# A change to a kernel

A Trainium2 kernel in raw Bass. Each change is traced through the code before it is run; then its result is given, and at the end why.

## The inputs

The reference program's inputs, by name, type and shape:

~~~text
L0_attn_x: float32 [2, 1024, 128]
L0_attn_nu_log: float32 [64]
L0_attn_theta_log: float32 [64]
L0_attn_gamma_log: float32 [64]
L0_attn_B_re: float32 [64, 128]
L0_attn_B_im: float32 [64, 128]
L0_attn_C_re: float32 [128, 64]
L0_attn_C_im: float32 [128, 64]
L0_attn_D: float32 [128, 128]
L0_ffn_Wr1: float32 [128, 32]
L0_ffn_br1: float32 [32]
L0_ffn_Wr2: float32 [32, 8]
L0_ffn_br2: float32 [8]
L0_ffn_Ws1: float32 [128, 512]
L0_ffn_bs1: float32 [512]
L0_ffn_Ws2: float32 [512, 128]
L0_ffn_bs2: float32 [128]
L0_ffn_We1: float32 [8, 128, 512]
L0_ffn_be1: float32 [8, 512]
L0_ffn_We2: float32 [8, 512, 128]
L0_ffn_be2: float32 [8, 128]
~~~

## The kernel

This version passes the check below. Parts that the changes do not touch are left out, as marked.

~~~python
from contextlib import ExitStack
import concourse.bass as bass
from concourse import mybir
F32 = mybir.dt.float32
BF16 = mybir.dt.bfloat16
I32 = mybir.dt.int32
U32 = mybir.dt.uint32
ALU = mybir.AluOpType
ACT = mybir.ActivationFunctionType
AX = mybir.AxisListType
P = 128
TILES = 16
GROUPS = 4
TG = TILES // GROUPS
GT = TG * P
SEQ_GROUPS = 2
NS = 64
C = 128
I = 512
IC = I // P
E = 8
K = 2
R = 32
TOKENS = TILES * P
# ... lines 25 to 32 stand in the diff
OW2, OB1, OB2, WCOLS = I, 2 * I, 2 * I + IC, 2 * I + IC + C
EPS = 1e-5
TO_INT = 12582912.0
TWO_PI_HI, TWO_PI_LO = 6.28125, 0.0019353071795864769
PI_DOWN = 3.1415925
assert ROUND % RING == 0 and ROUND % AHEAD == 0 and UNITS % RING == 0
def seq_moe_kernel(nc, x, prm, bt, ct, dt, wr1, br1, wr2, br2, shw, bs2, exw, be2, out):
    xn_dram = nc.dram_tensor("xn_rows", [TOKENS, C], F32, kind="Internal").ap()
    y_dram = nc.dram_tensor("y_rows", [K * TOKENS + UNITS * P, C], F32, kind="Internal").ap()
    with ExitStack() as ctx:
        def sb(name, shape, dtype=F32):
            return ctx.enter_context(nc.sbuf_tensor(name, shape, dtype))
        def sem(name):
            return ctx.enter_context(nc.semaphore(name))
        ident = sb("ident", [P, P])
# ... lines 48 to 54 stand in the diff
        step_iota = sb("step_iota", [P, TOKENS // P])
        spare_iota = sb("spare_iota", [P, UNITS])
        rank_iota = sb("rank_iota", [P, E])
        restart = sb("restart", [P, E, BLOCKS])
        euler = sb("euler", [P, 1])
        inv_euler = sb("inv_euler", [P, 1])
        neg_half = sb("neg_half", [P, TG])
        sign = sb("sign", [P, 1])
        half_pi = sb("half_pi", [P, 1])
        prm_s = sb("prm_s", [P, 3])
        bt_s = sb("bt_s", [P, 2, P])
        ct_s = sb("ct_s", [P, 2, C])
        cw = sb("cw", [P, 2, C])
        dt_s = sb("dt_s", [P, C])
        wr1_s = sb("wr1_s", [P, R])
        br1_s = sb("br1_s", [R, 1])
        wr2_s = sb("wr2_s", [R, E])
        br2_s = sb("br2_s", [P, E])
        shw_s = sb("shw_s", [P, OB2])
        bs2_s = sb("bs2_s", [P, C])
        exw_s = sb("exw_s", [P, E * WCOLS])
        pw = sb("pw", [P, 5])
# ... lines 77 to 79 left out
        turns = sb("turns", [P, 2, FINE + COARSE + 1])
        pause = sb("pause", [P, 1])
        cos = sb("cos", [P, GT])
        sin = sb("sin", [P, GT])
        cos_t = sb("cos_t", [P, GT])
        sin_t = sb("sin_t", [P, GT])
        carry = sb("carry", [P, P])
        fine, coarse = turns[:, :, 0:FINE], turns[:, :, FINE:]
        xs = sb("xs", [P, TILES, C])
# ... lines 89 to 101 stand in the diff
        h1 = sb("h1", [R, TOKENS])
        lg = sb("lg", [P, TILES, E])
        lmax = sb("lmax", [P, TILES])
        gates = sb("gates", [P, TILES, E])
        rest = sb("rest", [P, TILES, E])
        pick = sb("pick", [P, TILES, E])
        gsum = sb("gsum", [P, TILES])
        ginv = sb("ginv", [P, TILES])
        top = sb("top", [P, K, TILES])
        key = sb("key", [P, TILES])
        wk = sb("wk", [P, K, TILES])
        wtmp = sb("wtmp", [P, 3, TILES])
# ... lines 114 to 118 left out
        units_to = sb("units_to", [P, E])
# ... lines 120 to 124 left out
        pu = sb("pu", [P, BLOCKS])
        pr = sb("pr", [P, BLOCKS])
        in_row = sb("in_row", [P, BLOCKS, P], BF16)
        in_unit = sb("in_unit", [P, BLOCKS, UNITS], BF16)
        from_who = sb("from_who", [P, BLOCKS, 2, UNITS], BF16)
        inv = sb("inv", [P, 2, UNITS])
        spare = sb("spare", [P, UNITS])
        dest = sb("dest", [P, UNITS])
        dest_u = sb("dest_u", [P, UNITS], U32)
# ... lines 134 to 140 stand in the diff
        xgt = sb("xgt", [P, RING, P])
        he = sb("he", [P, RING, IC, P])
        ys = sb("ys", [P, RING, C])
        yk = [t[:].rearrange("p g (i c) -> p (g i) c", c=C) for t in (t1, t2)]
        bank = [ctx.enter_context(nc.psum_tensor(f"bank{i}", [P, GT], F32)) for i in range(8)]
# ... lines 146 to 162 stand in the diff
        scattered = [sem(f"scattered{b}") for b in range(RING)]
        turned_x, xgt_made, s1_done, h_made, s2_done, ys_made, w_set = (
            sem(n) for n in ("turned_x", "xgt_made", "s1_done", "h_made", "s2_done", "ys_made", "w_set"))
        ld_y = [sem(f"ld_y{g}") for g in range(GROUPS)]
        summed, stored = sem("summed"), sem("stored")
        CONSTS = 22
        y_view = y_dram[0:K * TOKENS, :].rearrange("(k i p) c -> p k i c", k=K, p=P)
        x_view = x.rearrange("b (i p) c -> p (b i) c", p=P)
        out_view = out.rearrange("b (i p) c -> p (b i) c", p=P)
        xn_view = xn_dram.rearrange("(i p) c -> p i c", p=P)
        def tiles(g):
            return slice(TG * g, TG * g + TG)
        def toks(g):
            return slice(GT * g, GT * g + GT)
        block = ctx.enter_context(nc.Block())
        @block.sync
        def _(sp):
            sp.dma_start(prm_s[:], prm).then_inc(ld_prm, 16)
            for g in range(GROUPS):
                sp.dma_start(xs[:, tiles(g), :], x_view[:, tiles(g), :]).then_inc(ld_x[g], 16)
                if g == 0:
                    sp.dma_start(bt_s[:], bt).then_inc(ld_b, 16)
            sp.dma_start(ct_s[:], ct).then_inc(ld_c, 16)
            sp.dma_start(dt_s[:], dt).then_inc(ld_c, 16)
            sp.dma_start(wr1_s[:], wr1).then_inc(ld_r, 16)
            sp.dma_start(br1_s[:], br1).then_inc(ld_r, 16)
            sp.dma_start(wr2_s[:], wr2).then_inc(ld_r, 16)
            sp.dma_start(br2_s[:], br2.broadcast_to([P, E])).then_inc(ld_r, 16)
            sp.dma_start(bs2_s[:], bs2.broadcast_to([P, C])).then_inc(ld_sh, 16)
            sp.dma_start(shw_s[:], shw).then_inc(ld_sh, 16)
            ex = exw_s[:].rearrange("p (e w) -> p e w", e=E)
# ... lines 194 to 200 stand in the diff
            for g in range(GROUPS):
                for k in range(K):
                    sp.dma_start(yk[k][:, tiles(g), :], y_view[:, k, tiles(g), :]).then_inc(ld_y[g], 16)
            for g in range(GROUPS):
                sp.wait_ge(summed, TG * (g + 1))
                sp.dma_start(out_view[:, tiles(g), :], acc[:, tiles(g), :]).then_inc(stored, 16)
            sp.wait_ge(stored, 16 * GROUPS)
            sp.wait_ge(xn_stored, 16 * GROUPS)
        @block.gpsimd
        def _(pool):
            pool.memset(euler[:], 2.718281828459045).then_inc(cst, 1)
            pool.memset(inv_euler[:], 0.36787944117144233).then_inc(cst, 1)
            pool.memset(neg_half[:], -0.5).then_inc(cst, 1)
            pool.memset(half_pi[:], 1.5707963267948966).then_inc(cst, 1)
            pool.iota(steps[:, 0:FINE], [[1, FINE]], base=1, channel_multiplier=0,
                      allow_small_or_imprecise_dtypes=True).then_inc(cst, 1)
            pool.iota(steps[:, FINE:], [[FINE, COARSE + 1]], base=0, channel_multiplier=0,
                      allow_small_or_imprecise_dtypes=True).then_inc(cst, 1)
            pool.wait_ge(ld_prm, 16)
            pool.wait_ge(cst, 4)
            pool.tensor_tensor(pw[:, 0:1], euler[:], prm_s[:, 1:2], ALU.pow).then_inc(powed, 1)
            pool.tensor_tensor(pw[:, 1:2], euler[:], prm_s[:, 0:1], ALU.pow).then_inc(powed, 1)
            pool.tensor_tensor(pw[:, 3:4], euler[:], prm_s[:, 2:3], ALU.pow).then_inc(powed, 1)
            pool.wait_ge(powed, 3)
            pool.tensor_tensor(pw[:, 2:3], inv_euler[:], pw[:, 1:2], ALU.pow).then_inc(powed, 1)
            pool.memset(ident[:], 0.0).then_inc(cst, 1)
            pool.wait_ge(cst, 7)
            pool.affine_select(out=ident[:], in_=ident[:], compare_op=ALU.not_equal, fill=1.0, base=0,
                               pattern=[[-1, P]], channel_multiplier=1).then_inc(cst, 1)
# ... lines 230 to 238 stand in the diff
            def start_acc(g):
                if g == 0:
                    pool.wait_ge(ld_sh, 32)
# ... lines 242 to 248 stand in the diff
                               pattern=[[-1, P]], channel_multiplier=1).then_inc(cst, 1)
# ... lines 250 to 264 stand in the diff
                               pattern=[[1, P]], channel_multiplier=-1).then_inc(cst, 1)
            for t, n, step, base, cm in (
                (row_iota, P, 1, 0, 0), (unit_iota, UNITS + 2, 1, 0, 0), (block_iota, BLOCKS, 1, 1, 0),
                (part_iota, 1, 1, 0, 1), (step_iota, TOKENS // P, P, 0, 0),
                (spare_iota, UNITS, P, K * TOKENS + P, 1), (rank_iota, E, -1, E, 0),
            ):
                pool.iota(t[:], [[step, n]], base=base, channel_multiplier=cm,
                          allow_small_or_imprecise_dtypes=True).then_inc(cst, 1)
# ... lines 273 to 288 stand in the diff
            def gather(u):
                b = u % AHEAD
                if u == 0:
                    pool.wait_ge(idx_made, 2)
                    pool.wait_ge(xn_stored, 16 * GROUPS)
                if u >= AHEAD:
                    pool.wait_ge(turned_x, u - AHEAD + 1)
                pool.indirect_dma_start(xg[:, b, :], None, xn_dram,
# ... lines 297 to 302 left out
            for u in range(UNITS + AHEAD):
                if u < UNITS:
                    gather(u)
                if u >= AHEAD:
                    scatter(u - AHEAD)
        @block.scalar
        def _(act):
            act.wait_ge(angled, 1)
# ... lines 311 to 350 stand in the diff
                    if c % 2 == 0:
                        act.wait_ge(s1_done, u * 2 + c // 2 + 1)
                    act.activation(he[:, b, c, :], HU[b][c // 2][:, c % 2 * P:c % 2 * P + P], ACT.Silu,
                                   bias=wring[:, b, OB1 + c:OB1 + c + 1]).then_inc(h_made, 1)
            for u in range(ROUND):
                unit(u, u)
            with act.Fori(1, ROUNDS) as r:
                for n in range(ROUND):
                    unit(r * ROUND + n, n)
# ... lines 360 to 362 left out
        def _(v):
            links = [0]
            def link(ins):
                links[0] += 1
                ins.then_inc(dve, 1)
                v.wait_ge(dve, links[0])
            def stats(n, g, src, signal):
                for i in range(TG * g, TG * g + TG):
                    ins = v.bn_stats(bn[:, n, i, :], src[:, i, :])
                link(ins)
                for i in range(TG * g, TG * g + TG):
# ... lines 374 to 383 stand in the diff
            link(v.tensor_scalar(ang[:, 0:1].bitcast(U32), pw[:, 0:1].bitcast(U32), 0xFFFFF000, None, ALU.bitwise_and))
            v.tensor_scalar(ang[:, 2:3], pw[:, 0:1], 0.15915494309189535, None, ALU.mult)
            link(v.tensor_tensor(ang[:, 1:2], pw[:, 0:1], ang[:, 0:1], ALU.subtract))
            v.wait_ge(cst, 6)
            v.tensor_scalar(angs[:, 0, :], steps[:], ang[:, 0:1], None, ALU.mult)
            link(v.tensor_scalar(angs[:, 1, :], steps[:], ang[:, 2:3], TO_INT, ALU.mult, ALU.add))
            link(v.tensor_scalar(angs[:, 1, :], angs[:, 1, :], TO_INT, None, ALU.subtract))
            link(v.scalar_tensor_tensor(angs[:, 0, :], angs[:, 1, :], -TWO_PI_HI, angs[:, 0, :], ALU.mult, ALU.add))
            link(v.scalar_tensor_tensor(angs[:, 0, :], angs[:, 1, :], -TWO_PI_LO, angs[:, 0, :], ALU.mult, ALU.add))
            link(v.scalar_tensor_tensor(angs[:, 0, :], steps[:], ang[:, 1:2], angs[:, 0, :], ALU.mult, ALU.add))
            link(v.tensor_scalar(angs[:, 2, :], angs[:, 0, :], PI_DOWN, -PI_DOWN, ALU.min, ALU.max))
# ... lines 395 to 458 stand in the diff
            v.wait_ge(ld_r, 64)
            link(v.tensor_tensor(lg[:], lgp, br2_s[:, None, :].broadcast_to(wide), ALU.add))
# ... lines 461 to 469 stand in the diff
                link(v.tensor_reduce(top[:, k, :], left[:], AX.X, ALU.max))
                link(v.tensor_tensor(pick[:], left[:], top[:, k, :, None].broadcast_to(wide), ALU.is_equal))
                link(v.tensor_tensor(pick[:], pick[:], rank_iota[:, None, :].broadcast_to(wide), ALU.mult))
                link(v.tensor_reduce(key[:], pick[:], AX.X, ALU.max))
                ins = v.tensor_tensor(chosen[:, k, :, :], pick[:], key[:, :, None].broadcast_to(wide), ALU.is_equal)
                if k == 0:
                    link(ins)
                    link(v.scalar_tensor_tensor(rest[:], chosen[:, 0, :, :], -2.0, gates[:], ALU.mult, ALU.add))
# ... lines 478 to 490 stand in the diff
                                 step_iota[:, None, :].broadcast_to([P, E, 16]), ALU.is_gt))
            link(v.tensor_reduce(units[:], full[:], AX.X, ALU.add))
            link(v.tensor_tensor_scan(units_to[:], ones[:, 0:E], units[:], 0.0, ALU.mult, ALU.add))
            link(v.tensor_tensor(first[:], units_to[:], units[:], ALU.subtract))
            v.tensor_tensor(posn[:], upto[:], tot.rearrange("p (e j) -> p e j", e=E), ALU.subtract)
            link(v.tensor_scalar(first[:], first[:], float(P), None, ALU.mult))
            link(v.tensor_tensor(posn[:], posn[:], first[:, :, None].broadcast_to([P, E, BLOCKS]), ALU.add))
            link(v.tensor_tensor(posn[:], posn[:], ps.rearrange("p (e j) -> p e j", e=E), ALU.add))
            link(v.tensor_tensor(posn[:], posn[:], chosen[:].rearrange("p k i e -> p e (k i)"), ALU.mult))
            link(v.tensor_reduce(pos[:], posn[:].rearrange("p e j -> p j e"), AX.X, ALU.add))
            link(v.tensor_copy(pos_i[:], pos[:]))
            v.tensor_scalar(pu_i[:], pos_i[:], 7, None, ALU.logical_shift_right)
            link(v.tensor_scalar(pr_i[:], pos_i[:], P - 1, None, ALU.bitwise_and))
            v.tensor_copy(pu[:], pu_i[:])
            link(v.tensor_copy(pr[:], pr_i[:]))
            per_unit = [P, BLOCKS, UNITS]
            v.tensor_tensor(in_unit[:], pu[:, :, None].broadcast_to(per_unit),
# ... lines 508 to 530 stand in the diff
            link(v.scalar_tensor_tensor(dest[:], inv[:, 1, :], float(P), inv[:, 0, :], ALU.mult, ALU.add))
            link(v.scalar_tensor_tensor(dest[:], dest[:], -float(P), spare[:], ALU.add, ALU.add))
# ... lines 533 to 538 stand in the diff
                v.wait_ge(turned_x, u + 1)
                v.tensor_copy(xgt[:, b, :], TB[:, 0:P]).then_inc(xgt_made, 1)
            def take_y(u, b, landed):
                v.wait_ge(s2_done, u + 1)
                if landed is not None:
                    v.wait_ge(scattered[b], landed)
                v.tensor_tensor(ys[:, b, :], YB[:, 0:C], wring[:, b, OB2:], ALU.add).then_inc(ys_made, 1)
            regs = [v.alloc_register(f"offset{n}") for n in range(ROUND)]
# ... lines 547 to 561 left out
            v.wait_ge(who_made, 1)
# ... lines 563 to 580 left out
            for g in range(GROUPS):
                v.wait_ge(ld_y[g], 32)
                for k in range(K):
                    for i in range(TG * g, TG * g + TG):
                        ins = v.scalar_tensor_tensor(acc[:, i, :], yk[k][:, i, :], wk[:, k, i:i + 1], acc[:, i, :],
                                                     ALU.mult, ALU.add)
                        if k == K - 1:
                            ins.then_inc(summed, 1)
                    if k == 0:
                        link(v.tensor_copy(pause[:], wk[:, 0, 0:1]))
# ... lines 591 to 600 stand in the diff
                    if g:
                        pe.wait_ge(turned, 2 * (g - 1) + n + 1)
                    pe.matmul(HB[n][:], bt_s[:, n, :], xnt[:, toks(g)], start=True, stop=True).then_inc(bu_done, 1)
            def outputs(g):
                if g:
                    pe.wait_ge(x1_made, g)
                pe.wait_ge(u1_made, g + 1)
# ... lines 608 to 614 stand in the diff
                ins.then_inc(y_done, 1)
            def router(g):
                pe.wait_ge(xn2t_made, g + 1)
                if g:
# ... lines 619 to 665 stand in the diff
                    pe.wait_ge(sh_added, g)
                else:
# ... lines 668 to 693 stand in the diff
                if n:
                    pe.wait_ge(xgt_made, u)
                else:
                    pe.wait_ge(xnt_made, GROUPS)
                pe.transpose(TB[:, 0:P], xg[:, n % AHEAD, :], ident[:]).then_inc(turned_x, 1)
            def up(u, n):
                b = n % RING
                if n == 0:
                    pe.wait_ge(sh_act, IC * GROUPS)
                    pe.wait_ge(sh_added, GROUPS)
                pe.wait_ge(w_set, u + 1)
                pe.wait_ge(xgt_made, u + 1)
                for c in range(IC):
                    ins = pe.matmul(HU[b][c // 2][:, c % 2 * P:c % 2 * P + P], wring[:, b, c * P:c * P + P],
                                    xgt[:, b, :], start=True, stop=True)
                    if c % 2:
                        ins.then_inc(s1_done, 1)
            def down(u, n):
# ... lines 712 to 714 left out
                else:
                    pe.wait_ge(xn2t_made, GROUPS)
                for c in range(IC):
                    pe.wait_ge(h_made, u * IC + c + 1)
                    ins = pe.matmul(YB[:, 0:C], he[:, b, c, :], wring[:, b, OW2 + c * C:OW2 + c * C + C],
                                    start=(c == 0), stop=(c == IC - 1))
                ins.then_inc(s2_done, 1)
# ... lines 722 to 740 left out
def kernel(**inputs):
# ... lines 742 to 770 left out
    shape = a["attn_x"].shape
# ... lines 772 to 775 left out
~~~

## The check

Each version is built for the chip and then run in the instruction-level simulator with its race detector on. The run must end, and the outputs must be finite and agree with the reference within bounds. A version can fail by a data race, a semaphore race, a deadlock, NaN or inf, wrong values, a read of memory that it has not written, or a refusal by the build. The simulator fills memory that was never written with NaN and refuses most reads of bytes that still belong to an earlier tile.

## Change 1, to the kernel above

~~~diff
--- before.py
+++ after.py
@@ -25,8 +25,8 @@
 BLOCKS = K * TILES
 UNITS = K * TOKENS // P + E - 1
 RING = 3
-AHEAD = 6
-ROUND = 6
+AHEAD = 12
+ROUND = 12
 ROUNDS = UNITS // ROUND
 FINE = 32
 COARSE = GT // FINE
@@ -48,7 +48,7 @@
         before = sb("before", [P, P], BF16)
         ones = sb("ones", [P, P], BF16)
         swap = sb("swap", [P, P])
-        row_iota = sb("row_iota", [P, P])
+        row_iota = sb("row_iota", [P, P], BF16)
         unit_iota = sb("unit_iota", [P, UNITS + 2])
         block_iota = sb("block_iota", [P, BLOCKS])
         part_iota = sb("part_iota", [P, 1])
@@ -89,13 +89,12 @@
         xn = sb("xn", [P, TILES, C])
         xnt = sb("xnt", [P, TOKENS])
         x1 = sb("x1", [P, TILES, C])
-        acc = sb("acc", [P, TILES, C])
+        acc = xs
         xn2t = sb("xn2t", [P, TOKENS])
         bn = sb("bn", [P, 2, TILES, 6])
         mv = sb("mv", [P, 2, TILES, 2])
         veps = sb("veps", [P, 2, TILES])
         rstd = sb("rstd", [P, 2, TILES])
-        nmr = sb("nmr", [P, 2, TILES])
         t1 = sb("t1", [P, GROUPS, GT])
         t2 = sb("t2", [P, GROUPS, GT])
         zs = sb("zs", [P, GROUPS, GT])
@@ -134,7 +133,7 @@
         tok_u = sb("tok_u", [P, UNITS], U32)
         past = sb("past", [1, UNITS + 2, E])
         who = sb("who", [1, UNITS + 2])
-        who_i = sb("who_i", [1, ROUND * (ROUNDS + 1) + 2], I32)
+        who_i = sb("who_i", [1, UNITS + 2], I32)
         hs = sb("hs", [P, 2, IC, GT])
         wring = sb("wring", [P, RING, WCOLS])
         xg = sb("xg", [P, AHEAD, C])
@@ -146,17 +145,18 @@
         HB = bank[0:3]
         HU = [(bank[0], bank[7]), (bank[1], bank[6]), (bank[2], bank[5])]
         TB, YB = bank[3], bank[4]
-        YF = bank[5:7]
+        YF = bank[5]
+        RB = bank[6]
         LB = bank[7]
         ld_x = [sem(f"ld_x{g}") for g in range(GROUPS)]
         ld_prm, ld_b, ld_c, ld_r, ld_sh, ld_ex = (sem(n) for n in ("ld_prm", "ld_b", "ld_c", "ld_r", "ld_sh", "ld_ex"))
         cst, powed, sined, angled, tabled, sin_made = (sem(n) for n in ("cst", "powed", "sined", "angled", "tabled", "sin_made"))
-        stats1, rstd1, nmr1, xn1_made, t1_done, xnt_made = (sem(n) for n in ("stats1", "rstd1", "nmr1", "xn1_made", "t1_done", "xnt_made"))
-        bu_done, turned, v_made, scanned, u1_made, u2_made, carried = (sem(n) for n in ("bu_done", "turned", "v_made", "scanned", "u1_made", "u2_made", "carried"))
-        y_done, x1_made, stats2, rstd2, nmr2, xn2_made, t2_done, xn2t_made = (sem(n) for n in ("y_done", "x1_made", "stats2", "rstd2", "nmr2", "xn2_made", "t2_done", "xn2t_made"))
+        stats1, rstd1, xn1_made, t1_done, xnt_made = (sem(n) for n in ("stats1", "rstd1", "xn1_made", "t1_done", "xnt_made"))
+        bu_done, turned, scanned, u1_made, u2_made, carried = (sem(n) for n in ("bu_done", "turned", "scanned", "u1_made", "u2_made", "carried"))
+        y_done, x1_made, stats2, rstd2, xn2_made, t2_done, xn2t_made = (sem(n) for n in ("y_done", "x1_made", "stats2", "rstd2", "xn2_made", "t2_done", "xn2t_made"))
         acc_made, h1_done, h1_made, lg_done, xn_stored = (sem(n) for n in ("acc_made", "h1_done", "h1_made", "lg_done", "xn_stored"))
-        dve, lmaxed, exped, wexp, routed, prefixed, posed, who_made, rows_made, inv_done, idx_made = (
-            sem(n) for n in ("dve", "lmaxed", "exped", "wexp", "routed", "prefixed", "posed", "who_made", "rows_made", "inv_done", "idx_made"))
+        dve, lmaxed, exped, wdiff, routed, prefixed, posed, who_made, rows_made, inv_done, idx_made = (
+            sem(n) for n in ("dve", "lmaxed", "exped", "wdiff", "routed", "prefixed", "posed", "who_made", "rows_made", "inv_done", "idx_made"))
         blocks_made = sem("blocks_made")
         sh1, sh_act, sh2, sh_added = (sem(n) for n in ("sh1", "sh_act", "sh2", "sh_added"))
         gathered = [sem(f"gathered{b}") for b in range(AHEAD)]
@@ -194,7 +194,7 @@
             sp.dma_start(ex[:, :, OB2:], be2.broadcast_to([P, E, C])).then_inc(ld_ex, 16)
             sp.dma_start(ex[:, :, 0:OB2], exw).then_inc(ld_ex, 16)
             for g in range(GROUPS):
-                sp.wait_ge(xn2_made, TG * (g + 1))
+                sp.wait_ge(xn2_made, g + 1)
                 sp.dma_start(xn_view[:, tiles(g), :], xn[:, tiles(g), :]).then_inc(xn_stored, 16)
             for b in range(RING):
                 sp.wait_ge(scattered[b], 16 * (UNITS // RING))
@@ -230,9 +230,6 @@
             def rstd_of(n, g, signal, ready):
                 pool.wait_ge(ready, g + 1)
                 pool.tensor_tensor(rstd[:, n, tiles(g)], veps[:, n, tiles(g)], neg_half[:], ALU.pow).then_inc(signal, 1)
-            def add_v(g):
-                pool.wait_ge(turned, 2 * (g + 1))
-                pool.tensor_tensor(t1[:, g, :], t1[:, g, :], t2[:, g, :], ALU.add).then_inc(v_made, 1)
             def turn_back(g):
                 pool.wait_ge(scanned, g + 1)
                 pool.tensor_tensor(t2[:, g, :], sin[:], zs[:, g, :], ALU.mult).then_inc(u2_made, 1)
@@ -242,7 +239,17 @@
                 pool.wait_ge(x1_made, g + 1)
                 pool.tensor_tensor(acc[:, tiles(g), :], x1[:, tiles(g), :],
                                    bs2_s[:, None, :].broadcast_to([P, TG, C]), ALU.add).then_inc(acc_made, 1)
+            pool.wait_ge(sined, 2)
+            shape = [P, COARSE, FINE]
+            cc, cs = (coarse[:, n, 0:COARSE][:, :, None].broadcast_to(shape) for n in (0, 1))
+            fc, fs = (fine[:, n, None, :].broadcast_to(shape) for n in (0, 1))
+            grid = [t[:].rearrange("p (m j) -> p m j", j=FINE) for t in (sin, sin_t)]
+            pool.tensor_tensor(grid[0], cc, fs, ALU.mult).then_inc(sin_made, 1)
             rstd_of(0, 0, rstd1, stats1)
+            pool.tensor_tensor(grid[1], cs, fc, ALU.mult).then_inc(sin_made, 1)
+            pool.wait_ge(sin_made, 2)
+            pool.tensor_tensor(sin[:], sin[:], sin_t[:], ALU.add).then_inc(sin_made, 1)
+            rstd_of(0, 1, rstd1, stats1)
             pool.memset(swap[:], 0.0).then_inc(cst, 1)
             pool.wait_ge(cst, 9)
             pool.affine_select(out=swap[:], in_=swap[:], compare_op=ALU.not_equal, fill=1.0, base=NS,
@@ -250,15 +257,6 @@
             pool.wait_ge(cst, 10)
             pool.affine_select(out=swap[:], in_=swap[:], compare_op=ALU.not_equal, fill=-1.0, base=-NS,
                                pattern=[[-1, P]], channel_multiplier=1).then_inc(cst, 1)
-            pool.wait_ge(sined, 2)
-            shape = [P, COARSE, FINE]
-            cc, cs = (coarse[:, n, 0:COARSE][:, :, None].broadcast_to(shape) for n in (0, 1))
-            fc, fs = (fine[:, n, None, :].broadcast_to(shape) for n in (0, 1))
-            grid = [t[:].rearrange("p (m j) -> p m j", j=FINE) for t in (sin, sin_t)]
-            pool.tensor_tensor(grid[0], cc, fs, ALU.mult).then_inc(sin_made, 1)
-            pool.tensor_tensor(grid[1], cs, fc, ALU.mult).then_inc(sin_made, 1)
-            pool.wait_ge(sin_made, 2)
-            pool.tensor_tensor(sin[:], sin[:], sin_t[:], ALU.add).then_inc(sin_made, 1)
             pool.memset(ones[:], 1.0).then_inc(cst, 1)
             pool.wait_ge(cst, 12)
             pool.affine_select(out=before[:], in_=ones[:], compare_op=ALU.is_gt, fill=0.0, base=0,
@@ -273,16 +271,14 @@
             pool.memset(restart[:], 1.0).then_inc(cst, 1)
             pool.wait_ge(cst, 21)
             pool.memset(restart[:, :, 0:1], 0.0).then_inc(cst, 1)
-            for k in range(1, GROUPS + 2):
-                if k >= 2:
-                    rstd_of(1, k - 2, rstd2, stats2)
-                if k < GROUPS:
-                    rstd_of(0, k, rstd1, stats1)
-                if k - 1 < GROUPS:
-                    add_v(k - 1)
-                    turn_back(k - 1)
-                if k >= 2:
-                    start_acc(k - 2)
+            for g in range(GROUPS + 1):
+                if g + 2 < GROUPS:
+                    rstd_of(0, g + 2, rstd1, stats1)
+                if g < GROUPS:
+                    turn_back(g)
+                if g:
+                    rstd_of(1, g - 1, rstd2, stats2)
+                    start_acc(g - 1)
             pool.wait_ge(rows_made, 1)
             pool.tensor_tensor(from_who[:, :, 1, :], in_unit[:],
                                block_iota[:, :, None].broadcast_to([P, BLOCKS, UNITS]), ALU.mult).then_inc(blocks_made, 1)
@@ -311,40 +307,40 @@
             act.wait_ge(cst, 4)
             act.activation(turns[:, 1, :], angs[:, 2, :], ACT.Sin).then_inc(sined, 1)
             act.activation(turns[:, 0, :], angs[:, 3, :], ACT.Sin, bias=half_pi[:], scale=-1.0).then_inc(sined, 1)
-            def normalize(n, g, src, ready, signal):
-                act.wait_ge(ready, g + 1)
-                for i in range(TG * g, TG * g + TG):
-                    act.activation(xn[:, i, :], src[:, i, :], ACT.Identity, bias=nmr[:, n, i:i + 1],
-                                   scale=rstd[:, n, i:i + 1]).then_inc(signal, 1)
-            for k in range(GROUPS + 3):
-                if k < GROUPS:
-                    normalize(0, k, xs, nmr1, xn1_made)
-                if 2 <= k < GROUPS + 2:
-                    normalize(1, k - 2, x1, nmr2, xn2_made)
-                if k >= 3:
-                    g = k - 3
-                    act.wait_ge(h1_done, g + 1)
-                    if g == 0:
-                        act.wait_ge(ld_r, 64)
-                    act.activation(h1[:, toks(g)], HB[2][0:R, :], ACT.Relu, bias=br1_s[:]).then_inc(h1_made, 1)
-                if k < GROUPS:
-                    act.wait_ge(t1_done, k + 1)
-                    act.copy(xnt[:, toks(k)], TB[:]).then_inc(xnt_made, 1)
-                if 2 <= k < GROUPS + 2:
-                    act.wait_ge(t2_done, k - 1)
-                    act.copy(xn2t[:, toks(k - 2)], YB[:]).then_inc(xn2t_made, 1)
+            def take_t1(g):
+                act.wait_ge(t1_done, g + 1)
+                act.copy(xnt[:, toks(g)], TB[:]).then_inc(xnt_made, 1)
+            def take_t2(g):
+                act.wait_ge(t2_done, g + 1)
+                act.copy(xn2t[:, toks(g)], YB[:]).then_inc(xn2t_made, 1)
+            def take_router(g):
+                act.wait_ge(h1_done, g + 1)
+                if g == 0:
+                    act.wait_ge(ld_r, 64)
+                act.activation(h1[:, toks(g)], RB[0:R, :], ACT.Relu, bias=br1_s[:]).then_inc(h1_made, 1)
+            def shared_silu(n):
+                g, c = n // IC, n % IC
+                act.wait_ge(sh1, n + 1)
+                if g >= 2:
+                    act.wait_ge(sh2, g - 1)
+                act.activation(hs[:, g % 2, c, :], HB[n % 3][:], ACT.Silu,
+                               bias=shw_s[:, OB1 + c:OB1 + c + 1]).then_inc(sh_act, 1)
+            for g in range(GROUPS):
+                take_t1(g)
+            for g in range(GROUPS):
+                if g == GROUPS - 1:
+                    for n in range(3):
+                        shared_silu(n)
+                take_t2(g)
+                take_router(g)
             act.wait_ge(lmaxed, 1)
             act.activation(gates[:], lg[:], ACT.Exp).then_inc(exped, 1)
-            act.wait_ge(wexp, 1)
-            act.activation(wtmp[:, 1, :], wtmp[:, 0, :], ACT.Exp, scale=0.5).then_inc(exped, 1)
-            for g in range(GROUPS):
-                for c in range(IC):
-                    n = g * IC + c
-                    act.wait_ge(sh1, n + 1)
-                    if g >= 2:
-                        act.wait_ge(sh2, g - 1)
-                    act.activation(hs[:, g % 2, c, :], HB[n % 3][:], ACT.Silu,
-                                   bias=shw_s[:, OB1 + c:OB1 + c + 1]).then_inc(sh_act, 1)
+            for n in range(3, 6):
+                shared_silu(n)
+            act.wait_ge(wdiff, 1)
+            act.activation(wtmp[:, 1, :], wtmp[:, 0, :], ACT.Tanh, scale=0.25).then_inc(exped, 1)
+            for n in range(6, IC * GROUPS):
+                shared_silu(n)
             def unit(u, n):
                 b = n % RING
                 for c in range(IC):
@@ -374,10 +370,12 @@
                     ins = v.bn_aggr(mv[:, n, i, :], bn[:, n, i, :])
                 link(ins)
                 v.tensor_scalar(veps[:, n, tiles(g)], mv[:, n, tiles(g), 1], EPS, None, ALU.add).then_inc(signal, 1)
-            def offset(n, g, ready, signal):
+            def normalize(n, g, src, ready, signal):
                 v.wait_ge(ready, g + 1)
-                v.scalar_tensor_tensor(nmr[:, n, tiles(g)], mv[:, n, tiles(g), 0], -1.0, rstd[:, n, tiles(g)],
-                                       ALU.mult, ALU.mult).then_inc(signal, 1)
+                for i in range(TG * g, TG * g + TG):
+                    ins = v.tensor_scalar(xn[:, i, :], src[:, i, :], mv[:, n, i, 0:1], rstd[:, n, i:i + 1],
+                                          ALU.subtract, ALU.mult)
+                ins.then_inc(signal, 1)
             v.memset(sign[0:NS, :], 1.0)
             v.memset(sign[NS:P, :], -1.0)
             v.wait_ge(powed, 1)
@@ -395,64 +393,67 @@
             v.scalar_tensor_tensor(angs[:, 3, :], angs[:, 2, :], -1.0, angs[:, 2, :], ALU.mult, ALU.max).then_inc(angled, 1)
             v.wait_ge(ld_x[0], 16)
             stats(0, 0, xs, stats1)
-            def rotation():
-                v.wait_ge(sined, 2)
-                shape = [P, COARSE, FINE]
-                cc, cs = (coarse[:, m, 0:COARSE][:, :, None].broadcast_to(shape) for m in (0, 1))
-                fc, fs = (fine[:, m, None, :].broadcast_to(shape) for m in (0, 1))
-                grid = [t[:].rearrange("p (m j) -> p m j", j=FINE) for t in (cos, cos_t)]
-                v.tensor_tensor(grid[0], cc, fc, ALU.mult)
-                link(v.tensor_tensor(grid[1], cs, fs, ALU.mult))
-                link(v.tensor_tensor(cos[:], cos[:], cos_t[:], ALU.subtract))
+            v.wait_ge(sined, 2)
+            shape = [P, COARSE, FINE]
+            cc, cs = (coarse[:, m, 0:COARSE][:, :, None].broadcast_to(shape) for m in (0, 1))
+            fc, fs = (fine[:, m, None, :].broadcast_to(shape) for m in (0, 1))
+            grid = [t[:].rearrange("p (m j) -> p m j", j=FINE) for t in (cos, cos_t)]
+            v.tensor_tensor(grid[0], cc, fc, ALU.mult)
+            link(v.tensor_tensor(grid[1], cs, fs, ALU.mult))
+            normalize(0, 0, xs, rstd1, xn1_made)
+            link(v.tensor_tensor(cos[:], cos[:], cos_t[:], ALU.subtract))
+            v.wait_ge(ld_x[1], 16)
+            stats(0, 1, xs, stats1)
+            v.wait_ge(powed, 4)
+            v.tensor_tensor(pw[:, 4:5], pw[:, 3:4], sign[:], ALU.mult)
+            v.wait_ge(ld_c, 32)
+            v.tensor_scalar(cw[:, 0, :], ct_s[:, 0, :], sign[:], None, ALU.mult).then_inc(tabled, 1)
+            v.tensor_scalar(cw[:, 1, :], ct_s[:, 1, :], -1.0, None, ALU.mult).then_inc(tabled, 1)
+            normalize(0, 1, xs, rstd1, xn1_made)
+            def make_carry():
                 v.wait_ge(cst, 11)
                 link(v.tensor_scalar(carry[:], swap[:], coarse[:, 1, COARSE:COARSE + 1], None, ALU.mult))
-                v.wait_ge(ld_c, 32)
                 v.scalar_tensor_tensor(carry[:], ident[:], coarse[:, 0, COARSE:COARSE + 1], carry[:],
                                        ALU.mult, ALU.add).then_inc(tabled, 1)
-                v.tensor_scalar(cw[:, 0, :], ct_s[:, 0, :], sign[:], None, ALU.mult).then_inc(tabled, 1)
-                v.tensor_scalar(cw[:, 1, :], ct_s[:, 1, :], -1.0, None, ALU.mult).then_inc(tabled, 1)
             def turn(g):
                 v.wait_ge(bu_done, 2 * g + 1)
-                if g == 0:
-                    v.wait_ge(powed, 4)
-                    link(v.tensor_tensor(pw[:, 4:5], pw[:, 3:4], sign[:], ALU.mult))
                 v.scalar_tensor_tensor(t1[:, g, :], HB[0][:], pw[:, 3:4], cos[:], ALU.mult, ALU.mult).then_inc(turned, 1)
                 v.wait_ge(bu_done, 2 * g + 2)
                 if g == 0:
                     v.wait_ge(sin_made, 3)
                 v.scalar_tensor_tensor(t2[:, g, :], HB[1][:], pw[:, 4:5], sin[:], ALU.mult, ALU.mult).then_inc(turned, 1)
             def scan(g):
-                v.wait_ge(v_made, g + 1)
+                link(v.tensor_tensor(t1[:, g, :], t1[:, g, :], t2[:, g, :], ALU.add))
                 start = 0.0
                 if g % SEQ_GROUPS:
                     v.wait_ge(carried, g // SEQ_GROUPS + 1)
-                    start = LB[:, GT - 1:GT]
+                    start = HB[2][:, 0:1]
                 v.tensor_tensor_scan(zs[:, g, :], pw[:, 2:3].broadcast_to([P, GT]), t1[:, g, :], start,
                                      ALU.mult, ALU.add).then_inc(scanned, 1)
                 v.wait_ge(scanned, g + 1)
                 v.tensor_tensor(t1[:, g, :], cos[:], zs[:, g, :], ALU.mult).then_inc(u1_made, 1)
-            for k in range(GROUPS + 2):
-                if k >= 2:
-                    g = k - 2
-                    v.wait_ge(y_done, g + 1)
-                    v.tensor_tensor(x1[:, tiles(g), :], xs[:, tiles(g), :],
-                                    YF[0][:].rearrange("p (i c) -> p i c", c=C), ALU.add).then_inc(x1_made, 1)
-                    v.wait_ge(x1_made, g + 1)
-                    stats(1, g, x1, stats2)
-                if 1 <= k < GROUPS:
-                    v.wait_ge(ld_x[k], 16)
-                    stats(0, k, xs, stats1)
-                if 1 <= k <= GROUPS:
-                    turn(k - 1)
-                if k >= 2:
-                    offset(1, k - 2, rstd2, nmr2)
-                if 1 <= k < GROUPS:
-                    offset(0, k, rstd1, nmr1)
-                if 1 <= k <= GROUPS:
-                    scan(k - 1)
-                if k == 0:
-                    offset(0, 0, rstd1, nmr1)
-                    rotation()
+            def residual(g):
+                v.wait_ge(y_done, g + 1)
+                v.tensor_tensor(x1[:, tiles(g), :], xs[:, tiles(g), :],
+                                YF[:].rearrange("p (i c) -> p i c", c=C), ALU.add).then_inc(x1_made, 1)
+                v.wait_ge(x1_made, g + 1)
+                stats(1, g, x1, stats2)
+            for g in range(GROUPS + 2):
+                if g < GROUPS:
+                    turn(g)
+                    if g + 2 < GROUPS:
+                        v.wait_ge(ld_x[g + 2], 16)
+                        stats(0, g + 2, xs, stats1)
+                if g >= 2:
+                    normalize(1, g - 2, x1, rstd2, xn2_made)
+                if g < GROUPS:
+                    scan(g)
+                    if g == 0:
+                        make_carry()
+                    if g + 2 < GROUPS:
+                        normalize(0, g + 2, xs, rstd1, xn1_made)
+                if 1 <= g <= GROUPS:
+                    residual(g - 1)
             wide = [P, TILES, E]
             v.wait_ge(lg_done, GROUPS)
             lgp = LB[:, 0:TILES * E].rearrange("p (i e) -> p i e", e=E)
@@ -461,9 +462,7 @@
             link(v.tensor_reduce(lmax[:], lg[:], AX.X, ALU.max))
             v.tensor_tensor(lg[:], lg[:], lmax[:, :, None].broadcast_to(wide), ALU.subtract).then_inc(lmaxed, 1)
             v.wait_ge(exped, 1)
-            link(v.tensor_reduce(gsum[:], gates[:], AX.X, ALU.add))
-            link(v.reciprocal(ginv[:], gsum[:]))
-            link(v.tensor_tensor(gates[:], gates[:], ginv[:, :, None].broadcast_to(wide), ALU.mult))
+            v.tensor_reduce(gsum[:], gates[:], AX.X, ALU.add)
             v.wait_ge(cst, CONSTS)
             left = gates
             for k in range(K):
@@ -478,13 +477,11 @@
                     left = rest
                 else:
                     ins.then_inc(routed, 1)
-            v.tensor_tensor(wtmp[:, 0, :], top[:, 1, :], top[:, 0, :], ALU.subtract).then_inc(wexp, 1)
-            v.wait_ge(exped, 2)
-            link(v.tensor_scalar(wtmp[:, 2, :], wtmp[:, 1, :], 1.0, None, ALU.add))
-            link(v.reciprocal(wk[:, 0, :], wtmp[:, 2, :]))
-            link(v.tensor_tensor(wk[:, 1, :], wk[:, 0, :], wtmp[:, 1, :], ALU.mult))
+            link(v.reciprocal(ginv[:], gsum[:]))
+            link(v.tensor_tensor(wtmp[:, 0, :], top[:, 1, :], top[:, 0, :], ALU.subtract))
+            v.tensor_tensor(wtmp[:, 0, :], wtmp[:, 0, :], ginv[:], ALU.mult).then_inc(wdiff, 1)
             v.wait_ge(prefixed, 2)
-            ps, tot = (YF[1][:, n * 256:n * 256 + 256] for n in (0, 1))
+            ps, tot = (RB[:, n * 256:n * 256 + 256] for n in (0, 1))
             link(v.tensor_tensor_scan(upto[:].rearrange("p e j -> p (e j)"), restart[:].rearrange("p e j -> p (e j)"),
                                       tot, 0.0, ALU.mult, ALU.add))
             link(v.tensor_tensor(full[:], upto[:, :, BLOCKS - 1:BLOCKS].broadcast_to([P, E, 16]),
@@ -508,23 +505,13 @@
                             unit_iota[:, None, 0:UNITS].broadcast_to(per_unit), ALU.is_equal).then_inc(rows_made, 1)
             v.wait_ge(rows_made, 1)
             v.tensor_scalar(from_who[:, :, 0, :], in_unit[:], part_iota[:], None, ALU.mult)
-            for q in range(4):
-                part = slice(q * BLOCKS // 4, (q + 1) * BLOCKS // 4)
-                per_row = [P, BLOCKS // 4, P]
-                v.tensor_tensor(in_row[:, part, :], pr[:, part, None].broadcast_to(per_row),
-                                row_iota[:, None, :].broadcast_to(per_row), ALU.is_equal).then_inc(posed, 1)
-            every = [1, UNITS + 2, E]
-            link(v.tensor_tensor(past[:], units_to[0:1, None, :].broadcast_to(every),
-                                 unit_iota[0:1, :, None].broadcast_to(every), ALU.is_le))
-            link(v.tensor_reduce(who[:], past[:], AX.X, ALU.add))
-            link(v.tensor_scalar(who[:], who[:], float(E - 1), float(WCOLS), ALU.min, ALU.mult))
-            v.tensor_copy(who_i[:, 0:UNITS + 2], who[:]).then_inc(who_made, 1)
+            for j in range(BLOCKS):
+                v.tensor_scalar(in_row[:, j, :], row_iota[:], pr[:, j:j + 1], None, ALU.is_equal).then_inc(posed, 1)
             def add_shared(g):
                 v.wait_ge(sh2, g + 1)
                 v.wait_ge(acc_made, g + 1)
                 v.tensor_tensor(acc[:, tiles(g), :], acc[:, tiles(g), :],
-                                YF[0][:].rearrange("p (i c) -> p i c", c=C), ALU.add).then_inc(sh_added, 1)
-            add_shared(0)
+                                YF[:].rearrange("p (i c) -> p i c", c=C), ALU.add).then_inc(sh_added, 1)
             v.wait_ge(inv_done, 1)
             link(v.tensor_copy(inv[:].rearrange("p n u -> p (n u)"), LB[:, P:P + 2 * UNITS]))
             v.scalar_tensor_tensor(spare[:], inv[:, 1, :], 0.0, spare_iota[:], ALU.is_equal, ALU.mult)
@@ -533,6 +520,16 @@
             v.tensor_copy(dest_u[:], dest[:]).then_inc(idx_made, 1)
             v.wait_ge(idx_made, 1)
             v.tensor_scalar(tok_u[:], dest_u[:], TOKENS - 1, None, ALU.bitwise_and).then_inc(idx_made, 1)
+            every = [1, UNITS + 2, E]
+            link(v.tensor_tensor(past[:], units_to[0:1, None, :].broadcast_to(every),
+                                 unit_iota[0:1, :, None].broadcast_to(every), ALU.is_le))
+            link(v.tensor_reduce(who[:], past[:], AX.X, ALU.add))
+            link(v.tensor_scalar(who[:], who[:], float(E - 1), float(WCOLS), ALU.min, ALU.mult))
+            v.tensor_copy(who_i[:], who[:]).then_inc(who_made, 1)
+            v.wait_ge(exped, 2)
+            v.tensor_scalar(wk[:, 0, :], wtmp[:, 1, :], -0.5, 0.5, ALU.mult, ALU.add)
+            v.tensor_scalar(wk[:, 1, :], wtmp[:, 1, :], 0.5, 0.5, ALU.mult, ALU.add)
+            add_shared(0)
             def set_weights(off, b):
                 v.tensor_copy(wring[:, b, :], exw_s[:, bass.ds(off, WCOLS)]).then_inc(w_set, 1)
             def take_x(u, b):
@@ -591,10 +588,18 @@
         @block.tensor
         def _(pe):
             def transposes(dst, src, g, ready, signal):
-                pe.wait_ge(ready, TG * (g + 1))
+                pe.wait_ge(ready, g + 1)
                 for i in range(TG):
                     ins = pe.transpose(dst[:, i * P:i * P + P], src[:, TG * g + i, :], ident[:])
                 ins.then_inc(signal, 1)
+            def first_turn(g):
+                if g:
+                    pe.wait_ge(xnt_made, g)
+                transposes(TB, xn, g, xn1_made, t1_done)
+            def second_turn(g):
+                if g:
+                    pe.wait_ge(xn2t_made, g)
+                transposes(YB, xn, g, xn2_made, t2_done)
             def inputs(g):
                 pe.wait_ge(xnt_made, g + 1)
                 for n in range(2):
@@ -608,7 +613,7 @@
                 pe.wait_ge(u2_made, g + 1)
                 for i in range(TG):
                     tok = slice(i * P, i * P + P)
-                    o = YF[0][:, i * C:i * C + C]
+                    o = YF[:, i * C:i * C + C]
                     pe.matmul(o, xnt[:, GT * g + i * P:GT * g + i * P + P], dt_s[:], start=True, stop=False)
                     pe.matmul(o, t1[:, g, tok], cw[:, 0, :], start=False, stop=False)
                     ins = pe.matmul(o, t2[:, g, tok], cw[:, 1, :], start=False, stop=True)
@@ -619,47 +624,29 @@
                     pe.wait_ge(h1_made, g)
                 else:
                     pe.wait_ge(ld_r, 64)
-                pe.matmul(HB[2][0:R, :], wr1_s[:], xn2t[:, toks(g)], start=True, stop=True).then_inc(h1_done, 1)
+                pe.matmul(RB[0:R, :], wr1_s[:], xn2t[:, toks(g)], start=True, stop=True).then_inc(h1_done, 1)
             def logits(g):
                 pe.wait_ge(h1_made, g + 1)
                 for i in range(TG * g, TG * g + TG):
                     ins = pe.matmul(LB[:, i * E:i * E + E], h1[:, i * P:i * P + P], wr2_s[:], start=True, stop=True)
                 ins.then_inc(lg_done, 1)
-            pe.wait_ge(cst, 8)
-            for k in range(GROUPS + 4):
-                if 2 <= k < GROUPS + 2:
-                    if k == 2:
-                        pe.wait_ge(ld_c, 32)
-                        pe.wait_ge(tabled, 3)
-                    outputs(k - 2)
-                if k >= 4:
-                    logits(k - 4)
-                if 2 <= k < GROUPS + 2 and k % SEQ_GROUPS == 0:
-                    pe.matmul(LB[:, GT - 1:GT], carry[:], zs[:, k - 2, GT - 1:GT], start=True, stop=True).then_inc(carried, 1)
-                if 1 <= k <= GROUPS:
-                    if k == 1:
-                        pe.wait_ge(ld_b, 16)
-                    inputs(k - 1)
-                if 3 <= k < GROUPS + 3:
-                    router(k - 3)
-                if k < GROUPS:
-                    if k:
-                        pe.wait_ge(xnt_made, k)
-                    transposes(TB, xn, k, xn1_made, t1_done)
-                if 2 <= k < GROUPS + 2:
-                    if k > 2:
-                        pe.wait_ge(xn2t_made, k - 2)
-                    transposes(YB, xn, k - 2, xn2_made, t2_done)
-            def shared_1(g):
-                for c in range(IC):
-                    n = g * IC + c
-                    if n == 0:
-                        pe.wait_ge(ld_sh, 32)
-                        pe.wait_ge(turned, 2 * GROUPS)
-                    if n >= 3:
-                        pe.wait_ge(sh_act, n - 2)
-                    pe.matmul(HB[n % 3][:], shw_s[:, c * P:c * P + P], xn2t[:, toks(g)],
-                              start=True, stop=True).then_inc(sh1, 1)
+            def turn_over(g):
+                if g == 0:
+                    pe.wait_ge(tabled, 3)
+                pe.wait_ge(scanned, g + 1)
+                pe.matmul(HB[2][:, 0:1], carry[:], zs[:, g, GT - 1:GT], start=True, stop=True).then_inc(carried, 1)
+            def shared_1(n):
+                g, c = n // IC, n % IC
+                if n == 0:
+                    pe.wait_ge(ld_sh, 32)
+                if n >= 3:
+                    pe.wait_ge(sh_act, n - 2)
+                elif n < 2:
+                    pe.wait_ge(turned, 2 * GROUPS)
+                else:
+                    pe.wait_ge(scanned, GROUPS)
+                pe.matmul(HB[n % 3][:], shw_s[:, c * P:c * P + P], xn2t[:, toks(g)],
+                          start=True, stop=True).then_inc(sh1, 1)
             def shared_2(g):
                 pe.wait_ge(sh_act, IC * (g + 1))
                 if g:
@@ -668,26 +655,64 @@
                     pe.wait_ge(x1_made, GROUPS)
                 for i in range(TG):
                     for c in range(IC):
-                        ins = pe.matmul(YF[0][:, i * C:i * C + C], hs[:, g % 2, c, i * P:i * P + P],
+                        ins = pe.matmul(YF[:, i * C:i * C + C], hs[:, g % 2, c, i * P:i * P + P],
                                         shw_s[:, OW2 + c * C:OW2 + c * C + C], start=(c == 0), stop=(c == IC - 1))
                 ins.then_inc(sh2, 1)
-            shared_1(0)
+            pe.wait_ge(cst, 8)
+            first_turn(0)
+            pe.wait_ge(ld_b, 16)
+            inputs(0)
+            first_turn(1)
+            inputs(1)
+            first_turn(2)
+            turn_over(0)
+            pe.wait_ge(ld_c, 32)
+            pe.wait_ge(tabled, 2)
+            outputs(0)
+            inputs(2)
+            first_turn(3)
+            outputs(1)
+            inputs(3)
+            second_turn(0)
+            turn_over(2)
+            outputs(2)
+            router(0)
+            second_turn(1)
+            outputs(3)
+            router(1)
+            logits(0)
+            second_turn(2)
+            router(2)
+            logits(1)
+            for n in range(3):
+                shared_1(n)
+            second_turn(3)
+            router(3)
+            logits(2)
+            logits(3)
+            for n in range(3, 6):
+                shared_1(n)
             pe.wait_ge(cst, CONSTS)
             pe.wait_ge(routed, 1)
             rows = chosen[:].rearrange("p k i e -> p e (k i)")
             for n, lhs in enumerate((before, ones)):
-                pe.matmul(YF[1][:, n * 256:n * 256 + 256], lhs[:], rows, start=True, stop=True).then_inc(prefixed, 1)
-            shared_1(1)
+                pe.matmul(RB[:, n * 256:n * 256 + 256], lhs[:], rows, start=True, stop=True).then_inc(prefixed, 1)
+            for n in (6, 7):
+                shared_1(n)
             shared_2(0)
+            for n in (8, 9):
+                shared_1(n)
             pe.wait_ge(blocks_made, 1)
-            pe.wait_ge(posed, 4)
             for j in range(BLOCKS):
+                pe.wait_ge(posed, j + 1)
                 ins = pe.matmul(LB[:, P:P + 2 * UNITS], in_row[:, j, :], from_who[:, j, :, :].rearrange("p n u -> p (n u)"),
                                 start=(j == 0), stop=(j == BLOCKS - 1))
             ins.then_inc(inv_done, 1)
-            shared_1(2)
+            for n in (10, 11):
+                shared_1(n)
             shared_2(1)
-            shared_1(3)
+            for n in range(12, 16):
+                shared_1(n)
             shared_2(2)
             def turn_x(u, n, landed):
                 pe.wait_ge(gathered[n % AHEAD], landed)
~~~

### Trace

1. Diff in order.
- AHEAD and ROUND go from 6 to 12: `xg`, `gathered`, the register list and the loop trips change.
- `row_iota` becomes bf16.
- `acc = xs`; `nmr` is gone; `who_i` is 41 wide.
- Banks: YF is bank 5, RB is bank 6, and the carry moves to HB[2] column 0.
- Semaphores `nmr1`, `nmr2` and `v_made` go; `wexp` becomes `wdiff`.
- xn stores wait on `g + 1`.
- Pool: `add_v` is removed, the sin work moves earlier, and the loop is reordered.
- Scalar: normalize leaves, take_t1/t2/router and shared_silu are reordered, and Exp becomes Tanh.
- Vector: normalize arrives; turn, scan, residual and the gate weights are rewritten; `posed` counts 32; `who` moves later.
- PE: explicit order, `turn_over`, and `shared_1(n)` per chunk.

2. Constants. UNITS = 32 + 7 = 39. 12 % 3, 12 % 12 and 39 % 3 are all 0, so the asserts hold. ROUNDS = 3 covers 36 units, as 6 x 6 did, leaving 3. `xg` grows 3 KiB per partition, while `acc` gives back 8 KiB. The reads of `who_i` stand in left-out lines; all 41 elements are written by `v.tensor_copy(who_i[:], who[:])`, and nothing printed reads further.

3. Does `acc = xs` destroy x too early? `start_acc` writes tiles(g) after `pool.wait_ge(x1_made, g + 1)`. The last reader of xs[g] is the residual add that makes that increment; normalize(0, g) feeds `xn1_made`, t1, xnt, outputs and `y_done` before it. The alias is ordered.

4. Units of `xn1_made` and `xn2_made`. Each normalize now makes one increment, on the last of four instructions, and the waits became `g + 1` in transposes and in the xn stores. They agree. xn[g] is overwritten by normalize(1, g) only after rstd2, hence after x1 and the first transpose.

5. HB[2] as carry. `turn_over(0)` waits `scanned` 1 and `tabled` 3; scan(1) waits `carried` 1. `turn_over(2)` waits `scanned` 3, so scan(1) has read column 0; scan(3) waits 3 // 2 + 1 = 2. `shared_1(2)` overwrites the bank after `scanned` 4. RB takes the prefix matmuls after `routed`, which follows all logits and thus all h1 reads. YF: outputs(g) waits `x1_made` g, and shared_2(0) waits 4. These banks are kept apart.

6. Does the new order close a cycle?
- First trip: PE inputs(0) needs `xnt_made` 1; first_turn(1) needs `xn1_made` 2, made before turn(0). Pool has issued rstd_of(0, 1), which needs stats(0, 1); that sits after normalize(0, 0).
- Middle: Vector turn(2) needs `bu_done` 5, from inputs(2), which follows outputs(0) needing `u1_made` 1 and `u2_made` 1. Pool's g = 0 supplies `u2_made`. normalize(1, 0) needs rstd2 1 from Pool's g = 1.
- End: normalize(1, 3) at g = 5 needs rstd2 4, from residual(3) at g = 4. Scalar's silu 0..2 sit before take_t2(3), as PE's shared_1 0..2 sit before second_turn(3).
- Tail: Scalar's tanh waits `wdiff`, which needs no later PE work. No cycle appears.

7. Gate algebra. d = (top1 - top0) / sum. The old w0 = 1 / (1 + exp(d / 2)) equals 0.5 - 0.5 tanh(d / 4), and w1 takes the opposite sign; both match. Picking on unnormalised exponentials in (0, 1] keeps the ranking, and -2 still pushes the first choice below. gsum is unlinked, but many linked instructions complete after it before `reciprocal(ginv...)`.

8. `row_iota` in bf16 holds 0..127 exactly. The per-partition scalar pr is fp32 and linked. PE waits `posed` j + 1 before using `in_row[:, j, :]`. Legal and ordered.

9. What replaced `add_v`? Formerly Pool did `pool.wait_ge(turned, 2 * (g + 1))` before adding t1 and t2. Now Vector does `link(v.tensor_tensor(t1[:, g, :], t1[:, g, :], t2[:, g, :], ALU.add))`, and no Vector line waits on `turned`. link waits after its own instruction, so it does not protect that instruction's inputs. Are the two turn writes complete?
- g = 0 and g = 1: stats(0, g + 2) stands between, and its links wait on instructions later than turn. Vector is a strict FIFO, so those trips are covered.
- g = 2: `g + 2 < GROUPS` is false. Sequence: t1 write (`turned` 5), wait `bu_done` 6, t2 write (`turned` 6), normalize(1, 0) waiting `rstd2` 1, four tensor_scalar, then the add. `rstd2` 1 comes from `stats2` 1, made at g = 1. `bu_done` 6 needs only `turned` 4. Nothing waits for t1[:, 2] or t2[:, 2].
- g = 3: the same, with normalize(1, 1) and `rstd2` 2.

10. Can issue order stand in? The Trainium skill's VectorE page states that the drain does not make a same-engine read-after-write safe, though on the chip a semaphore or one intervening op each removes the stale read it measured. Here four ops intervene, so silicon may well return good data. The check, however, has a race detector. The kernel waits even with distance: four bn_stats are linked before bn_aggr, and in the final sum `link(v.tensor_copy(pause[:], wk[:, 0, 0:1]))` is inserted although three other accumulations already separate each pair on the same tile. That discipline fits a detector that wants a wait or an explicit drain on every same-engine dependence on Vector.

11. A second place of the kind. The old turn had `link(v.tensor_tensor(pw[:, 4:5], ...))`; the new line has no link. After it come two cw ops (`tabled`, not waited on by Vector), normalize(0, 1) waiting `rstd1` 2 from an earlier stats, then turn(0). `bu_done` 1 and 2 come from inputs(0), needing only `xnt_made` 1; `sin_made` 3 is Pool's. The t2 instruction then reads `pw[:, 4:5]`. No semaphore orders that write before this read, and this place is met before step 9's.

12. Other unlinked writes. wk is written without link, but its readers follow `ld_y`, behind scatters that wait on `ys_made` from later Vector instructions. cw goes to PE under `tabled` 2. carry is linked, then published as `tabled` 3. The scan's zs and x1 have self-waits.

13. Weighing. Banks, counts, algebra and waiting order hold on the printed lines. Two Vector dependences lost their waits: `pw[:, 4:5]` first, then t1/t2 for groups 2 and 3. Both exist on every schedule. The forecast is a data race reported at the `pw[:, 4:5]` read; values would probably still be right. What remains uncertain is whether the detector excuses distant same-engine accesses, and how the unseen `who_i` reads are bounded.

Verdict before the run: it fails with a data race (chance of passing: 24 in 100).

### Result

The version failed with a data race.

~~~text
RaceCondition: Single-core race (core 0)
READ(pw) without proper synchronization with prior op WRITE(pw) which is DVE instruction #39, but this READ is only synchronized with DVE instructions through #38.
Prior Instruction I-882 : DVE TensorTensor wait:S[powed]>=4 out=[dt.float32@pw_set+4:[[5, 128], [1, 1]]] in=[dt.float32@pw_set+3:[[5, 128], [1, 1]], dt.float32@sign_set:[[1, 128], [1, 1]]] op=AluOpType.mult 
Current Instruction I-895 : DVE TensorScalarPtr wait:S[sin_made]>=3 out=[dt.float32@t2_set:[[2048, 128], [1, 512]]] in=[dt.float32@bank1_set:[[512, 128], [1, 512]], dt.float32@pw_set+4:[[5, 128], [1, 1]], dt.float32@sin_set:[[512, 128], [1, 512]]] op0=AluOpType.mult reverse0=False op1=AluOpType.mult reverse1=False apply_transpose=False is_tensor_scalar_addr=False is_scalar_tensor_tensor=True is_tensor_tensor_scan=False negate_second_output=False  update:S[turned]++1
~~~

## Trying a fix

Step 11 found it: instruction #39, I-882, writes `pw[:, 4:5]` without a link; I-895, the `t2` instruction of `turn(0)`, reads it synchronized only through #38. Step 9's missing `turned` wait is the same slip, so both need a completion wait.

~~~diff
--- before.py
+++ after.py
@@ -406,5 +406,5 @@
             stats(0, 1, xs, stats1)
             v.wait_ge(powed, 4)
-            v.tensor_tensor(pw[:, 4:5], pw[:, 3:4], sign[:], ALU.mult)
+            link(v.tensor_tensor(pw[:, 4:5], pw[:, 3:4], sign[:], ALU.mult))
             v.wait_ge(ld_c, 32)
             v.tensor_scalar(cw[:, 0, :], ct_s[:, 0, :], sign[:], None, ALU.mult).then_inc(tabled, 1)
@@ -424,4 +424,5 @@
                 v.scalar_tensor_tensor(t2[:, g, :], HB[1][:], pw[:, 4:5], sin[:], ALU.mult, ALU.mult).then_inc(turned, 1)
             def scan(g):
+                v.wait_ge(turned, 2 * (g + 1))
                 link(v.tensor_tensor(t1[:, g, :], t1[:, g, :], t2[:, g, :], ALU.add))
                 start = 0.0
~~~

The link completes the `pw[:, 4:5]` write before `turn(0)`, and `turned` at `2 * (g + 1)` covers both products before each addition. Vector has already issued all the counted increments, so neither wait can close a cycle; `link` keeps its own count, and no memory is added. The main risk is a fault hidden behind this one, most likely in the `who_i` reads on left-out lines or in the longer rounds. The printed orders otherwise hold, which favours a pass. Chance of passing: 82 in 100.

The patched version passed the check.

The pass confirms that the two edits together clear the check; it was not run on a chip, and no run tested the `turned` wait alone. The patch cures the fault by giving both dependences a completion wait. For groups 0 and 1 the new wait adds no order, since `stats(0, g + 2)` already links past both products. Vector gives up issuing on past the `pw[:, 4:5]` write and, for groups 2 and 3, starting the addition before both products are complete; every other line of the change stays.

## Why change 1 failed

The deciding rule comes from the message: program order on the Vector engine (DVE) is not synchronization. Before the change the write stood inside `turn` for group 0 under its own `link`, and Pool's `add_v` waited for `turned` ahead of the addition, with Vector's scan behind `v_made`.

On a chip, the Trainium skill's VectorE page measured that one intervening DVE op removes the stale read; seven stand here, so likely only the checker objects. Not run on a chip.

The trace in hindsight. The verdict before the run was right: steps 10 and 11 decided it. Step 9's "Nothing waits for t1[:, 2] or t2[:, 2]" is false as worded: `inputs(3)` makes PE wait for `turned` 5 and 6; Vector waits for `bu_done` 7 and 8 only after the add, so its finding still stands, though no message reached it. Step 12's scatter chain for wk rested on left-out lines. The first run settles the first of step 13's two doubts: this detector does not excuse same-engine accesses on Vector with seven instructions between them. The doubt about `who_i` did not come true either: the patched version keeps the same `who_i` and passes.

To carry over. When a change moves a same-engine write or merges another engine's work into it, list each dropped `link` or semaphore wait and ask which remaining wait the detector can credit; program order and distance did not count here.
